# Set-up phase before batch 0 of the graph-attention kernel: weight-row products, bias constants and their loads, and the order of the batch-0 preparation on PE, ACT and DVE

A Trainium2 kernel in raw Bass, reviewed for correctness before it was run.

## The reference

~~~python
import numpy as np
import jax
import jax.numpy as jnp
def _softmax(x, axis=-1):
    return jax.nn.softmax(x, axis=axis)
def _gelu(x):
    return jax.nn.gelu(x, approximate=True)
def _silu(x):
    return jax.nn.silu(x)
def _sigmoid(x):
    return jax.nn.sigmoid(x)
def _layernorm(x, axis=-1, eps=1e-05):
    m = jnp.mean(x, axis=axis, keepdims=True)
    v = jnp.var(x, axis=axis, keepdims=True)
    return (x - m) / jnp.sqrt(v + eps)
def _scatter_add(tgt, idx, src, axis=0):
    return tgt.at[idx].add(src)
def _segment_sum(src, seg, n):
    return jax.ops.segment_sum(src, seg, n)
kernel_name = 'mk_adj_resnorm_d1_adj_r2_8eed48'
def setup_inputs(seed: int=0):
    np.random.seed(seed)
    _w = jnp.asarray
    def _rec_inputs():
        import jax
        import jax.numpy as jnp
        _gk = jax.random.key(seed)
        x = -0.0005207 + 1.001 * jax.random.normal(jax.random.fold_in(_gk, 1), (16, 512, 128), jnp.float32)
        _a = jax.random.bernoulli(jax.random.fold_in(_gk, 2), 0.015625, (16, 512, 512))
        _af = _a.astype(jnp.float32)
        adj = _af
        return (x, adj)
    x, adj = _rec_inputs()
    def _L0_gnn_setup():
        import jax, jax.numpy as jnp
        import numpy as np
        DIM = 128
        HEADS = 8
        BS = 8
        N = 512
        NEG = -1000000000.0
        key = jax.random.key(seed)
        ks = jax.random.split(key, 8)
        feats = jax.random.normal(ks[0], (BS, N, DIM), dtype=jnp.float32)
        adj_mat = (jax.random.uniform(ks[1], (BS, N, N)) < 0.1).astype(jnp.float32)
        s = 1.0 / np.sqrt(DIM)
        fc_w = jax.random.normal(ks[2], (DIM, DIM * HEADS), dtype=jnp.float32) * s
        fc_b = jnp.zeros((DIM * HEADS,), dtype=jnp.float32)
        q_w = jax.random.normal(ks[3], (DIM, 1), dtype=jnp.float32) * s
        q_b = jnp.zeros((1,), dtype=jnp.float32)
        k_w = jax.random.normal(ks[4], (DIM, 1), dtype=jnp.float32) * s
        k_b = jnp.zeros((1,), dtype=jnp.float32)
        fp_w = jax.random.normal(ks[5], (DIM * HEADS, DIM), dtype=jnp.float32) * (1.0 / np.sqrt(DIM * HEADS))
        fp_b = jnp.zeros((DIM,), dtype=jnp.float32)
        return {'feats': feats, 'adj_mat': adj_mat, 'fc_w': fc_w, 'fc_b': fc_b, 'q_w': q_w, 'q_b': q_b, 'k_w': k_w, 'k_b': k_b, 'fp_w': fp_w, 'fp_b': fp_b}
    _L0_gnn_all = _L0_gnn_setup()
    _L0_gnn_in = {k: v for k, v in _L0_gnn_all.items() if k in ('fc_w', 'fc_b', 'q_w', 'q_b', 'k_w', 'k_b', 'fp_w', 'fp_b')}
    del _L0_gnn_all
    return {'x': x, 'adj': adj, 'L0_gnn_fc_w': _L0_gnn_in['fc_w'], 'L0_gnn_fc_b': _L0_gnn_in['fc_b'], 'L0_gnn_q_w': _L0_gnn_in['q_w'], 'L0_gnn_q_b': _L0_gnn_in['q_b'], 'L0_gnn_k_w': _L0_gnn_in['k_w'], 'L0_gnn_k_b': _L0_gnn_in['k_b'], 'L0_gnn_fp_w': _L0_gnn_in['fp_w'], 'L0_gnn_fp_b': _L0_gnn_in['fp_b']}
def reference(x, adj, L0_gnn_fc_w, L0_gnn_fc_b, L0_gnn_q_w, L0_gnn_q_b, L0_gnn_k_w, L0_gnn_k_b, L0_gnn_fp_w, L0_gnn_fp_b):
    import jax
    import jax.numpy as jnp
    def _L0_gnn_ref(feats, adj_mat, fc_w, fc_b, q_w, q_b, k_w, k_b, fp_w, fp_b):
        import jax, jax.numpy as jnp
        import numpy as np
        DIM = 128
        HEADS = 8
        BS = 8
        N = 512
        NEG = -1000000000.0
        bs, n, dim = feats.shape
        feat_proj = (feats @ fc_w + fc_b).reshape(bs, n, HEADS, dim).transpose(0, 2, 1, 3)
        q = feat_proj @ q_w + q_b
        k = feat_proj @ k_w + k_b
        logits = q + jnp.swapaxes(k, -1, -2)
        masked = logits + (1.0 - adj_mat[:, None]) * NEG
        masked = jax.nn.leaky_relu(masked, negative_slope=0.01)
        attn = jax.nn.softmax(masked, axis=-1)
        out = attn @ feat_proj
        out = out.transpose(0, 2, 1, 3).reshape(bs, n, HEADS * dim)
        out = out @ fp_w + fp_b + feats
        return jax.nn.sigmoid(out)
    x = _layernorm(x + _L0_gnn_ref(x, adj, L0_gnn_fc_w, L0_gnn_fc_b, L0_gnn_q_w, L0_gnn_q_b, L0_gnn_k_w, L0_gnn_k_b, L0_gnn_fp_w, L0_gnn_fp_b), axis=-1)
    return x
_drawn_inputs = setup_inputs
def setup_inputs(seed=0):
    import zlib
    import numpy as np
    out = dict(_drawn_inputs(seed))
    spreads = {'L0_gnn_fc_b': (0.0, 0.458), 'L0_gnn_fp_b': (0.0, 0.478)}
    factors = {'L0_gnn_q_w': 3.061}
    for name, (base, spread) in spreads.items():
        noise = np.random.default_rng([zlib.crc32(name.encode()), seed]).standard_normal(out[name].shape)
        drawn = base * np.exp(spread * noise) if base else spread * noise
        out[name] = jnp.asarray(drawn.astype(out[name].dtype))
    for name, factor in factors.items():
        out[name] = (out[name] * factor).astype(out[name].dtype)
    return out
~~~

## The kernel before

This version passed the check below.

~~~python
import math
from contextlib import ExitStack
import concourse.bass as bass
from concourse import mybir
def graph_attention_resnorm(nc, x, adj, fc_w, fc_b, q_w, q_b, k_w, k_b, fp_w, fp_b, out):
    F32 = mybir.dt.float32
    BF16 = mybir.dt.bfloat16
    ALU = mybir.AluOpType
    ACT = mybir.ActivationFunctionType
    AX = mybir.AxisListType
    BATCHES, N, D = x.shape
    H = fc_w.shape[1] // D
    P = 128
    NC = N // P
    HALF = H // 2
    GU = NC * 2
    SLOPE = 0.01
    EPS = 1e-5
    FLOOR = 2.0 ** -60
    LOG_FLOOR = -60 * math.log(2.0)
    S_MAX = 1e38
    TINY = 1e-30
    ROWS = 48
    K0 = 32
    COLS = D + 1
    NT = 2
    NP = 4
    AHEAD = 2
    FIRST = 2
    assert P == D and H + H <= 16 and BATCHES % 2 == 0
    ctx = ExitStack()
    with ctx:
        def sb(name, shape, dtype=F32):
            return ctx.enter_context(nc.sbuf_tensor(name, shape, dtype))
        def pb(name, shape, dtype=F32):
            return ctx.enter_context(nc.psum_tensor(name, shape, dtype))
        def sem(name):
            return ctx.enter_context(nc.semaphore(name))
        W = [sb(f"W{n}", [P, NC, N]) for n in range(NP)]
        ident = sb("ident", [P, P])
        ones = sb("ones", [P, P])
        minus_half = sb("minus_half", [P, NC])
        fcw = sb("fcw", [P, H, D])
        fpw = sb("fpw", [P, H, D])
        wT = W[0][:].rearrange("p a b -> p (a b)")[:, 0:H * D].rearrange("p (h d) -> p h d", h=H)
        ident_bf = sb("ident_bf", [P, P], BF16)
        q_bc = sb("q_bc", [P, D])
        k_bc = sb("k_bc", [P, D])
        products = W[1][:].rearrange("p a b -> p (a b)")[:, 0:4 * D].rearrange("p (n d) -> p n d", n=4)
        fcb_rows = sb("fcb_rows", [H, D])
        fcb_cols = sb("fcb_cols", [P, H])
        fpb_row = sb("fpb_row", [1, D])
        const_row = sb("const_row", [1, D])
        qb_col = sb("qb_col", [H, 1])
        kb_col = sb("kb_col", [H, 1])
        row_const = sb("row_const", [H, 5])
        w_rows = sb("w_rows", [P, ROWS])
        row_scale = sb("row_scale", [ROWS, 1])
        row_negscale = sb("row_negscale", [ROWS, 1])
        row_shift = sb("row_shift", [ROWS, 1])
        row_bias = sb("row_bias", [ROWS, 1])
        V = sb("V", [P, H, D])
        v_sum = sb("v_sum", [P, D])
        out_const = sb("out_const", [P, D])
        x_in = [sb(f"x_in{q}", [P, NC, D]) for q in range(2)]
        adj_in = [sb(f"adj_in{q}", [P, NC, N]) for q in range(2)]
        xT = [sb(f"xT{q}", [P, N]) for q in range(2)]
        adjT = [sb(f"adjT{q}", [P, NC, N], BF16) for q in range(2)]
        R_bc = [sb(f"R_bc{q}", [P, H, N]) for q in range(2)]
        G = [sb(f"G{q}", [P, NC, H, COLS]) for q in range(2)]
        BS = [sb(f"BS{q}", [P, NC, 16]) for q in range(2)]
        x_const = [sb(f"x_const{q}", [P, NC, D]) for q in range(2)]
        x_half = [sb(f"x_half{q}", [P, NC, D]) for q in range(2)]
        mean_out = [sb(f"mean_out{q}", [P, D]) for q in range(2)]
        acc = [sb(f"acc{q}", [P, NC, D]) for q in range(2)]
        result = [sb(f"result{q}", [P, NC, D]) for q in range(2)]
        x_sum = sb("x_sum", [P, 1])
        x_mean_bc = sb("x_mean_bc", [P, P])
        k_max = sb("k_max", [ROWS, 1])
        q_kmax = sb("q_kmax", [H, 1])
        row_exp = sb("row_exp", [P, N])
        R_rows = sb("R_rows", [H, N])
        tanh_z = sb("tanh_z", [P, NC, D])
        y = sb("y", [P, NC, D])
        bn = sb("bn", [P, NC, 6])
        mean_var = sb("mean_var", [P, NC, 2])
        var_eps = sb("var_eps", [P, NC])
        rstd = sb("rstd", [P, NC])
        mean_rstd = sb("mean_rstd", [P, NC])
        empty_row = sb("empty_row", [P, NC])
        row_sum = sb("row_sum", [P, NC])
        row_inv = sb("row_inv", [P, NC])
        RS = sb("RS", [P, NT, NC, N])
        R_dram = nc.dram_tensor("R_dram", [2, H, N], F32, kind="Internal").ap()
        ps_head = [pb(f"ps_head{n}", [P, 2, 512]) for n in range(2)]
        ps_proj = [pb(f"ps_proj{n}", [P, 512]) for n in range(2)]
        ps_misc = pb("ps_misc", [P, 512])
        ps_adj = pb("ps_adj", [P, 512], BF16)
        def head_out(g, cols):
            v = ps_head[g % 2][:, :, 0:2 * COLS].rearrange("p a (c m) -> p a c m", m=COLS)
            return v[:, :, :, cols]
        s_fcw = [sem(f"fc_w_loaded{n}") for n in range(2)]
        s_qk = sem("q_k_weights_loaded")
        s_fcb = sem("fc_b_loaded")
        s_bias_in = sem("other_biases_loaded")
        s_fpw = sem("fp_w_loaded")
        s_ident = sem("ident_steps")
        s_set = sem("setup_vector_steps")
        s_wt_ps = sem("wT_in_psum")
        s_wt = sem("wT_copied")
        s_cols_ps = sem("fcb_cols_in_psum")
        s_cols = sem("fcb_cols_ready")
        s_wrows = sem("w_rows_ready")
        s_v_ps = sem("v_in_psum")
        s_v = sem("v_ready")
        s_vsum = sem("v_sum_ready")
        s_const_ps = sem("out_const_in_psum")
        s_constrow = sem("const_row_ready")
        s_x = [sem(f"x_loaded{q}") for q in range(2)]
        s_adj = [sem(f"adj_loaded{q}") for q in range(2)]
        s_rst = sem("R_rows_stored")
        s_rbc = [[sem(f"R_broadcast{q}_{part}") for part in range(2)] for q in range(2)]
        s_out = [sem(f"out_stored{q}") for q in range(2)]
        s_xt_ps = sem("xT_in_psum")
        s_xt = sem("xT_ready")
        s_rows_ps = sem("rows_in_psum")
        s_kmax = sem("k_max_steps")
        s_bias = sem("row_bias_ready")
        s_exp = sem("row_exp_ready")
        s_clamp = sem("R_rows_ready")
        s_bs_ps = sem("bs_in_psum")
        s_bs = sem("bs_ready")
        s_adj_ps = sem("adjT_in_psum")
        s_adjt = sem("adjT_ready")
        s_proj_ps = sem("proj_in_psum")
        s_proj = sem("proj_ready")
        s_proj0 = sem("batch_0_odd_proj_ready")
        s_xmean = sem("x_mean_ready")
        s_mean_ps = sem("mean_out_in_psum")
        s_mean = sem("mean_out_ready")
        s_xconst = sem("x_const_ready")
        s_xhalf = sem("x_half_ready")
        s_rs = sem("rs_tiles_ready")
        s_w = sem("weight_tiles_ready")
        s_head = sem("head_in_psum")
        s_norm = sem("head_added")
        s_sum = sem("row_sum_steps")
        s_z = sem("z_ready")
        s_tanh = sem("tanh_ready")
        s_y = sem("y_steps")
        s_aggr = sem("mean_var_ready")
        s_var = sem("variance_ready")
        s_rstd = sem("rstd_ready")
        s_shift = sem("mean_rstd_ready")
        s_res = sem("result_ready")
        x_v = x.rearrange("b (c p) d -> b p c d", p=P)
        adj_v = adj.rearrange("b (c p) n -> b p c n", p=P)
        out_v = out.rearrange("b (c p) d -> b p c d", p=P)
        def number(b):
            return b[1] * 2 + b[0]
        def after(b, n=1):
            k = b[0] + n
            return (k % 2, b[1] + k // 2)
        def is_loop(v):
            return not isinstance(v, int)
        def is_batch(b, n):
            return not is_loop(b[1]) and number(b) == n
        def up_to(b, per_batch, n):
            return b[1] * (2 * per_batch) + (b[0] * per_batch + n)
        def wait(eng, s, b, per_batch, n):
            count = up_to(b, per_batch, n)
            if is_loop(count) or count > 0:
                eng.wait_ge(s, count)
        def batches(eng, body):
            body((0, 0))
            with eng.Fori(0, BATCHES // 2 - 1) as i:
                body((1, i))
                body((0, i + 1))
            body((1, BATCHES // 2 - 1))
        block = ctx.enter_context(nc.Block())
        @block.sync
        def _(sp):
            for n in range(2):
                heads = slice(HALF * n, HALF * (n + 1))
                sp.dma_start(fcw[:, heads, :],
                             fc_w.rearrange("c (h d) -> c h d", h=H)[:, heads, :]).then_inc(s_fcw[n], 16)
                if n == 0:
                    sp.dma_start(q_bc[:], q_w.rearrange("d a -> a d").broadcast_to([P, D])).then_inc(s_qk, 16)
                    sp.dma_start(k_bc[:], k_w.rearrange("d a -> a d").broadcast_to([P, D])).then_inc(s_qk, 16)
            sp.dma_start(x_in[0][:], x_v[0]).then_inc(s_x[0], 16)
            sp.dma_start(fcb_rows[:], fc_b.rearrange("(h d) -> h d", h=H)).then_inc(s_fcb, 16)
            sp.dma_start(qb_col[:], q_b.rearrange("(a n) -> a n", a=1).broadcast_to([H, 1])).then_inc(s_bias_in, 16)
            sp.dma_start(kb_col[:], k_b.rearrange("(a n) -> a n", a=1).broadcast_to([H, 1])).then_inc(s_bias_in, 16)
            sp.dma_start(fpw[:], fp_w.rearrange("(h d) n -> d h n", h=H)).then_inc(s_fpw, 16)
            sp.dma_start(fpb_row[:], fp_b.rearrange("(a n) -> a n", a=1)).then_inc(s_bias_in, 16)
            sp.dma_start(adj_in[0][:], adj_v[0]).then_inc(s_adj[0], 16)
            sp.dma_start(x_in[1][:], x_v[1]).then_inc(s_x[1], 16)
            sp.dma_start(adj_in[1][:], adj_v[1]).then_inc(s_adj[1], 16)
            def spread_R(b):
                q = b[0]
                wait(sp, s_clamp, b, 1, 1)
                sp.dma_start(R_dram[q], R_rows[:]).then_inc(s_rst, 16)
                wait(sp, s_rst, b, 16, 16)
                wait(sp, s_rs, b, H * NC, -H * NC)
                for part, heads in enumerate((slice(0, FIRST), slice(FIRST, H))):
                    src = R_dram[q:q + 1, heads, :].rearrange("a h n -> a (h n)")
                    src = src.broadcast_to([P, (heads.stop - heads.start) * N])
                    sp.dma_start(R_bc[q][:, heads, :].rearrange("p h n -> p (h n)"),
                                 src).then_inc(s_rbc[q][part], 16)
            def load(b):
                q = b[0]
                wait(sp, s_xt, b, 1, -1)
                wait(sp, s_xconst, b, 1, -1)
                wait(sp, s_xhalf, b, 1, -1)
                sp.dma_start(x_in[q][:], x_v[number(b)]).then_inc(s_x[q], 16)
                wait(sp, s_adjt, b, NC, -NC)
                sp.dma_start(adj_in[q][:], adj_v[number(b)]).then_inc(s_adj[q], 16)
            def store(b):
                wait(sp, s_res, b, 1, 1)
                sp.dma_start(out_v[number(b)], result[b[0]][:]).then_inc(s_out[b[0]], 16)
            def body(b):
                if is_loop(b[1]) or number(b) + 2 < BATCHES:
                    load(after(b, 2))
                if not is_batch(b, BATCHES - 1):
                    spread_R(after(b))
                if not is_batch(b, 0):
                    store(after(b, -1))
            spread_R((0, 0))
            body((0, 0))
            with sp.Fori(0, BATCHES // 2 - 2) as i:
                body((1, i))
                body((0, i + 1))
            for n in range(BATCHES - 3, BATCHES):
                body((n % 2, n // 2))
            store((1, BATCHES // 2 - 1))
            for q in range(2):
                sp.wait_ge(s_out[q], 16 * (BATCHES // 2))
        @block.gpsimd
        def _(pool):
            pool.memset(ident[:], 0.0).then_inc(s_ident, 1)
            pool.memset(minus_half[:], -0.5).then_inc(s_ident, 1)
            pool.memset(row_exp[:], 0.0).then_inc(s_ident, 1)
            pool.wait_ge(s_ident, 3)
            pool.affine_select(out=ident[:], in_=ident[:], compare_op=ALU.not_equal, fill=1.0, base=0,
                               pattern=[[-1, P]], channel_multiplier=1).then_inc(s_ident, 1)
            def body(b):
                wait(pool, s_var, b, 1, 1)
                wait(pool, s_res, b, 1, 0)
                if is_loop(b[1]) or b[1] > 0:
                    pool.wait_ge(s_out[b[0]], b[1] * 16)
                pool.tensor_tensor(rstd[:], var_eps[:], minus_half[:], ALU.pow).then_inc(s_rstd, 1)
            body((0, 0))
            body((1, 0))
            with pool.Fori(0, BATCHES // 2 - 1) as i:
                body((0, i + 1))
                body((1, i + 1))
        @block.scalar
        def _(act):
            def wt_copy(n):
                act.wait_ge(s_wt_ps, n + 1)
                act.activation(wT[:, HALF * n:HALF * (n + 1), :],
                               ps_proj[n][:].rearrange("p (h d) -> p h d", h=HALF), ACT.Copy).then_inc(s_wt, 1)
            def v_copy():
                act.wait_ge(s_v_ps, 1)
                act.activation(V[:, 0:HALF, :], ps_head[1][:, 0, :].rearrange("p (h d) -> p h d", h=HALF),
                               ACT.Copy).then_inc(s_v, 1)
            def xt_copy(b):
                wait(act, s_xt_ps, b, 1, 1)
                wait(act, s_xmean, b, 1, 0)
                act.activation(xT[b[0]][:], ps_misc[:], ACT.Copy, accum_out=x_sum[:]).then_inc(s_xt, 1)
            def adj_copy(b, jc):
                wait(act, s_adj_ps, b, NC, jc + 1)
                act.activation(adjT[b[0]][:, jc, :], ps_adj[:], ACT.Copy).then_inc(s_adjt, 1)
            def rows_exp(b):
                wait(act, s_bias, b, 1, 1)
                if is_batch(b, 0):
                    act.wait_ge(s_ident, 4)
                wait(act, s_clamp, b, 1, 0)
                wait(act, s_bs_ps, b, 1, 0)
                act.activation(row_exp[0:ROWS, :], ps_misc[0:ROWS, :], ACT.Exp, bias=row_bias[:],
                               scale=row_scale[:]).then_inc(s_exp, 1)
            def proj_copy(b, u):
                jc, half = u // 2, u % 2
                if u == 0:
                    wait(act, s_bs, b, 1, 1)
                wait(act, s_proj_ps, b, GU, u + 1)
                for k in range(HALF):
                    h = HALF * half + k
                    a = act.activation(G[b[0]][:, jc, h, 0:D], ps_proj[u % 2][:, k * D:(k + 1) * D], ACT.Copy,
                                       scale=BS[b[0]][:, jc, h:h + 1])
                a.then_inc(s_proj, 2 if is_batch(b, 0) else 1)
            def mean_copy(b):
                wait(act, s_mean_ps, b, 1, 1)
                act.activation(mean_out[b[0]][:], ps_misc[:, 0:D], ACT.Copy).then_inc(s_mean, 1)
            def rs_tiles(b, h, chunks=range(NC)):
                q = b[0]
                if h in (0, FIRST) and 0 in chunks:
                    act.wait_ge(s_rbc[q][h // FIRST], b[1] * 16 + 16)
                if h == 0 and 0 in chunks:
                    wait(act, s_bs, b, 1, 1)
                for jc in chunks:
                    wait(act, s_w, b, H * NC, (h - NT) * NC + jc + 1)
                    act.activation(RS[:, h % NT, jc, :], R_bc[q][:, h, :], ACT.Copy,
                                   scale=BS[q][:, jc, H + h:H + h + 1]).then_inc(s_rs, 1)
            def x_half_of(b):
                q = b[0]
                act.wait_ge(s_x[q], b[1] * 16 + 16)
                wait(act, s_y, b, 2, -3)
                act.activation(x_half[q][:], x_in[q][:], ACT.Copy, bias=0.5).then_inc(s_xhalf, 1)
            def tanh(b):
                wait(act, s_z, b, 1, 1)
                act.activation(tanh_z[:], acc[b[0]][:], ACT.Tanh, scale=0.5).then_inc(s_tanh, 1)
            def normalize(b):
                wait(act, s_shift, b, 1, 1)
                for ic in range(NC):
                    a = act.activation(result[b[0]][:, ic, :], y[:, ic, :], ACT.Identity,
                                       bias=mean_rstd[:, ic:ic + 1], scale=rstd[:, ic:ic + 1])
                a.then_inc(s_res, 1)
            def prepare(b, slot):
                if slot == 1:
                    adj_copy(b, 0)
                    rows_exp(b)
                if slot == 2:
                    adj_copy(b, 1)
                if slot == 3:
                    proj_copy(b, 0)
                    proj_copy(b, 1)
                if slot == 4:
                    proj_copy(b, 2)
                    proj_copy(b, 3)
                    adj_copy(b, 2)
                if slot == 5:
                    proj_copy(b, 4)
                    proj_copy(b, 5)
                    adj_copy(b, 3)
                if slot == 6:
                    proj_copy(b, 6)
                    proj_copy(b, 7)
                if slot == 7:
                    x_half_of(b)
                    mean_copy(b)
            def body(b):
                final = is_batch(b, BATCHES - 1)
                for h in range(H):
                    ahead = (b, h + AHEAD) if h + AHEAD < H else (after(b), h + AHEAD - H)
                    if h == 0 and not final:
                        rs_tiles(*ahead, range(0, NC // 2))
                        xt_copy(after(b))
                        rs_tiles(*ahead, range(NC // 2, NC))
                    elif h + AHEAD < H or not final:
                        rs_tiles(*ahead)
                    if not is_batch(b, 0):
                        if h == 0:
                            tanh(after(b, -1))
                        if h == 6:
                            normalize(after(b, -1))
                    if not final:
                        prepare(after(b), h)
            wt_copy(0)
            wt_copy(1)
            xt_copy((0, 0))
            x_half_of((0, 0))
            v_copy()
            rows_exp((0, 0))
            adj_copy((0, 0), 0)
            proj_copy((0, 0), 0)
            adj_copy((0, 0), 1)
            proj_copy((0, 0), 2)
            adj_copy((0, 0), 2)
            adj_copy((0, 0), 3)
            proj_copy((0, 0), 4)
            rs_tiles((0, 0), 0)
            mean_copy((0, 0))
            proj_copy((0, 0), 6)
            for h in range(1, AHEAD):
                rs_tiles((0, 0), h)
            batches(act, body)
            last = (1, BATCHES // 2 - 1)
            tanh(last)
            normalize(last)
        @block.tensor
        def _(pe):
            pe.wait_ge(s_ident, 4)
            for n in range(2):
                pe.wait_ge(s_fcw[n], 16)
                for k in range(HALF):
                    t = pe.transpose(ps_proj[n][:, k * D:(k + 1) * D], fcw[:, HALF * n + k, :], ident[:])
                t.then_inc(s_wt_ps, 1)
            def folded_weights():
                pe.wait_ge(s_wt, 2)
                pe.wait_ge(s_fpw, 16)
                for n in range(2):
                    for k in range(HALF):
                        h = HALF * n + k
                        m = pe.matmul(ps_head[1][:, n, k * D:(k + 1) * D], wT[:, h, :], fpw[:, h, :],
                                      start=True, stop=True)
                    m.then_inc(s_v_ps, 1)
            def output_constant():
                pe.wait_ge(s_fcb, 16)
                pe.transpose(ps_head[0][:, 1, 0:H], fcb_rows[:], ident[0:H, 0:H]).then_inc(s_cols_ps, 1)
                pe.wait_ge(s_cols, 1)
                for h in range(H):
                    m = pe.matmul(ps_head[0][0:1, 0, 0:D], fcb_cols[:, h:h + 1], fpw[:, h, :], start=h == 0,
                                  stop=h == H - 1)
                m.then_inc(s_const_ps, 1)
            def spread_constant():
                pe.wait_ge(s_constrow, 1)
                pe.matmul(ps_head[0][:, 1, 0:D], ones[0:1, :], const_row[:], start=True,
                          stop=True).then_inc(s_const_ps, 1)
            def xt(b):
                q = b[0]
                pe.wait_ge(s_x[q], b[1] * 16 + 16)
                wait(pe, s_mean, b, 1, 0)
                for c in range(NC):
                    t = pe.transpose(ps_misc[:, c * P:(c + 1) * P], x_in[q][:, c, :], ident[:])
                t.then_inc(s_xt_ps, 1)
            def rows(b):
                if is_batch(b, 0):
                    pe.wait_ge(s_wrows, 1)
                wait(pe, s_xt, b, 1, 1)
                pe.matmul(ps_misc[0:ROWS, :], w_rows[:], xT[b[0]][:], start=True, stop=True).then_inc(s_rows_ps, 1)
            def adj_t(b, jc):
                q = b[0]
                if jc == 0:
                    pe.wait_ge(s_adj[q], b[1] * 16 + 16)
                wait(pe, s_adjt, b, NC, jc)
                upper = adj_in[q][:].bitcast(BF16).rearrange("p c (n t) -> p c n t", t=2)
                for ic in range(NC):
                    t = pe.transpose(ps_adj[:, ic * P:(ic + 1) * P], upper[:, ic, jc * P:(jc + 1) * P, 1],
                                     ident_bf[:])
                t.then_inc(s_adj_ps, 1)
            def bs(b):
                wait(pe, s_exp, b, 1, 1)
                for c in range(NC):
                    t = pe.transpose(ps_misc[:, c * P:(c + 1) * P], row_exp[:, c * P:(c + 1) * P], ident[:])
                t.then_inc(s_bs_ps, 1)
            def proj(b, u):
                jc, half = u // 2, u % 2
                if is_batch(b, 0) and u == 0:
                    pe.wait_ge(s_v, 2)
                if is_batch(b, 0) and u > 1:
                    pe.wait_ge(*((s_proj, u) if u % 2 == 0 else (s_proj0, u // 2)))
                if not is_batch(b, 0):
                    wait(pe, s_proj, b, GU, u - 1)
                pe.matmul(ps_proj[u % 2][:], xT[b[0]][:, jc * P:(jc + 1) * P],
                          V[:, HALF * half:HALF * (half + 1), :], start=True, stop=True).then_inc(s_proj_ps, 1)
            def mean(b):
                if is_batch(b, 0):
                    pe.wait_ge(s_vsum, 1)
                wait(pe, s_xmean, b, 1, 1)
                wait(pe, s_bs, b, 1, 1)
                pe.matmul(ps_misc[:, 0:D], x_mean_bc[:], v_sum[:], start=True, stop=True).then_inc(s_mean_ps, 1)
            def prepare(b, slot):
                if slot == 0:
                    adj_t(b, 0)
                if slot == 1:
                    adj_t(b, 1)
                if slot == 2:
                    proj(b, 0)
                    proj(b, 1)
                if slot == 3:
                    proj(b, 2)
                    proj(b, 3)
                    adj_t(b, 2)
                if slot == 4:
                    proj(b, 4)
                    proj(b, 5)
                    adj_t(b, 3)
                if slot == 5:
                    proj(b, 6)
                    proj(b, 7)
                if slot == 6:
                    mean(b)
            def head(b, h, chunks=range(NC)):
                if h == 0 and 0 in chunks:
                    wait(pe, s_proj, b, GU, GU)
                    if is_batch(b, 0):
                        pe.wait_ge(s_proj0, GU // 2)
                        pe.wait_ge(s_constrow, 2)
                if 0 in chunks:
                    wait(pe, s_norm, b, H, h - 1)
                for ic in chunks:
                    for jc in range(NC):
                        if ic == 0:
                            wait(pe, s_w, b, H * NC, h * NC + jc + 1)
                        o = (ic % 2) * COLS
                        m = pe.matmul(ps_head[h % 2][:, ic // 2, o:o + COLS],
                                      W[h % NP][:, jc, ic * P:(ic + 1) * P], G[b[0]][:, jc, h, :],
                                      start=jc == 0, stop=jc == NC - 1)
                if NC - 1 in chunks:
                    m.then_inc(s_head, 1)
            def body(b):
                final = is_batch(b, BATCHES - 1)
                if not final:
                    xt(after(b))
                for h in range(H):
                    if h in (0, 2) and not final:
                        head(b, h, range(0, NC // 2))
                        (rows, bs)[h // 2](after(b))
                        head(b, h, range(NC // 2, NC))
                    else:
                        head(b, h)
                    if not final:
                        prepare(after(b), h)
            xt((0, 0))
            rows((0, 0))
            folded_weights()
            bs((0, 0))
            adj_t((0, 0), 0)
            proj((0, 0), 0)
            proj((0, 0), 1)
            adj_t((0, 0), 1)
            proj((0, 0), 2)
            adj_t((0, 0), 2)
            proj((0, 0), 3)
            adj_t((0, 0), 3)
            proj((0, 0), 4)
            output_constant()
            proj((0, 0), 5)
            proj((0, 0), 6)
            mean((0, 0))
            proj((0, 0), 7)
            spread_constant()
            batches(pe, body)
        @block.vector
        def _(dve):
            steps = [0]
            def step(ins):
                steps[0] += 1
                ins.then_inc(s_set, 1)
                dve.wait_ge(s_set, steps[0])
            step(dve.memset(ones[:], 1.0))
            step(dve.memset(w_rows[:], 0.0))
            step(dve.memset(row_bias[:], 0.0))
            step(dve.memset(row_scale[:], 0.0))
            step(dve.memset(row_scale[0:H, :], SLOPE - 1.0))
            step(dve.memset(row_scale[K0:K0 + 2 * H, :], SLOPE - 1.0))
            step(dve.memset(row_scale[K0:K0 + H, :], 1.0))
            step(dve.tensor_scalar(row_negscale[:], row_scale[:], -1.0, None, ALU.mult))
            step(dve.memset(row_shift[K0:K0 + 2 * H, :], LOG_FLOOR))
            step(dve.memset(row_shift[K0:K0 + H, :], -LOG_FLOOR))
            dve.wait_ge(s_ident, 4)
            step(dve.tensor_copy(ident_bf[:], ident[:]))
            dve.wait_ge(s_qk, 2 * 16)
            for h in range(H):
                if h % HALF == 0:
                    dve.wait_ge(s_fcw[h // HALF], 16)
                for n, (vec, row) in enumerate(((q_bc, 0), (k_bc, K0))):
                    step(dve.scalar_tensor_tensor(out=products[:, (2 * h + n) % 4, :], in0=fcw[:, h, :], scalar=1.0,
                                                  in1=vec[:], op0=ALU.mult, op1=ALU.mult,
                                                  accum_out=w_rows[:, row + h:row + h + 1]))
            dve.tensor_copy(w_rows[:, K0 + H:K0 + 2 * H], w_rows[:, K0:K0 + H]).then_inc(s_wrows, 1)
            dve.wait_ge(s_fcb, 16)
            for n, vec in enumerate((q_bc, k_bc)):
                ins = dve.scalar_tensor_tensor(out=products[0:H, n, :], in0=fcb_rows[:], scalar=1.0, in1=vec[0:H, :],
                                               op0=ALU.mult, op1=ALU.mult, accum_out=row_const[:, n:n + 1])
            step(ins)
            step(dve.tensor_tensor(row_const[:, 2:3], row_const[:, 0:1], row_const[:, 1:2], ALU.add))
            dve.wait_ge(s_bias_in, 3 * 16)
            step(dve.tensor_tensor(row_const[:, 3:4], qb_col[:], kb_col[:], ALU.add))
            step(dve.tensor_tensor(row_const[:, 3:4], row_const[:, 2:3], row_const[:, 3:4], ALU.add))
            step(dve.tensor_scalar(row_const[:, 4:5], row_const[:, 3:4], SLOPE - 1.0, None, ALU.mult))
            def v_copy():
                dve.wait_ge(s_v_ps, 2)
                dve.tensor_copy(V[:, HALF:H, :],
                                ps_head[1][:, 1, :].rearrange("p (h d) -> p h d", h=HALF)).then_inc(s_v, 1)
            def proj_copy(u):
                jc, heads = u // 2, slice(HALF, H)
                dve.wait_ge(s_bs, 1)
                dve.wait_ge(s_proj_ps, u + 1)
                dve.tensor_tensor(G[0][:, jc, heads, 0:D], ps_proj[1][:].rearrange("p (h d) -> p h d", h=HALF),
                                  BS[0][:, jc, heads].unsqueeze(2).broadcast_to([P, HALF, D]),
                                  ALU.mult).then_inc(s_proj0, 1)
            def v_sum_of():
                dve.wait_ge(s_v, 2)
                dve.tensor_reduce(v_sum[:], V[:].rearrange("p h d -> p d h"), AX.X, ALU.add).then_inc(s_vsum, 1)
            def fc_b_columns():
                dve.wait_ge(s_cols_ps, 1)
                dve.tensor_copy(fcb_cols[:], ps_head[0][:, 1, 0:H]).then_inc(s_cols, 1)
            def output_constant():
                dve.wait_ge(s_const_ps, 1)
                dve.tensor_tensor(const_row[:], ps_head[0][0:1, 0, 0:D], fpb_row[:], ALU.add).then_inc(s_constrow, 1)
            def spread_constant():
                dve.wait_ge(s_const_ps, 2)
                dve.tensor_copy(out_const[:], ps_head[0][:, 1, 0:D]).then_inc(s_constrow, 1)
                dve.wait_ge(s_constrow, 2)
            def row_bias_of(b):
                wait(dve, s_mean_ps, b, 1, 0)
                wait(dve, s_xt, b, 1, 1)
                dve.tensor_scalar(x_mean_bc[:], ones[:], x_sum[:], 1.0 / N, ALU.mult, ALU.mult).then_inc(s_xmean, 1)
                wait(dve, s_rows_ps, b, 1, 1)
                wait(dve, s_exp, b, 1, 0)
                dve.tensor_reduce(k_max[K0:K0 + 2 * H, :], ps_misc[K0:K0 + 2 * H, :], AX.X,
                                  ALU.max).then_inc(s_kmax, 1)
                wait(dve, s_kmax, b, 2, 1)
                dve.tensor_scalar(row_bias[K0:K0 + 2 * H, :], k_max[K0:K0 + 2 * H, :],
                                  row_negscale[K0:K0 + 2 * H, :], row_shift[K0:K0 + 2 * H, :], ALU.mult, ALU.add)
                dve.tensor_copy(q_kmax[:], k_max[K0:K0 + H, :]).then_inc(s_kmax, 1)
                wait(dve, s_kmax, b, 2, 2)
                dve.tensor_scalar(row_bias[0:H, :], q_kmax[:], SLOPE - 1.0, row_const[:, 4:5],
                                  ALU.mult, ALU.add).then_inc(s_bias, 1)
            def clamp(b):
                wait(dve, s_exp, b, 1, 1)
                wait(dve, s_rst, b, 16, 0)
                dve.tensor_scalar(R_rows[:], row_exp[0:H, :], 1.0, None, ALU.min).then_inc(s_clamp, 1)
            def bs_copy(b):
                q = b[0]
                wait(dve, s_bs_ps, b, 1, 1)
                wait(dve, s_rs, b, H * NC, -H * NC)
                wait(dve, s_head, b, H, -H)
                v = ps_misc[:].rearrange("p (c r) -> p c r", r=P)
                dve.tensor_copy(G[q][:, :, :, D], v[:, :, K0:K0 + H])
                dve.tensor_scalar(BS[q][:], v[:, :, K0:K0 + 2 * H], S_MAX, None, ALU.min).then_inc(s_bs, 1)
            def residual(b):
                q = b[0]
                dve.wait_ge(s_x[q], b[1] * 16 + 16)
                dve.tensor_tensor(x_const[q][:], x_in[q][:], out_const[:].unsqueeze(1).broadcast_to([P, NC, D]),
                                  ALU.add).then_inc(s_xconst, 1)
            def weights(b, h):
                q = b[0]
                wait(dve, s_head, b, H, h - NP + 1)
                for jc in range(NC):
                    if h == 0:
                        wait(dve, s_adjt, b, NC, jc + 1)
                    wait(dve, s_rs, b, H * NC, h * NC + jc + 1)
                    dve.scalar_tensor_tensor(out=W[h % NP][:, jc, :], in0=RS[:, h % NT, jc, :],
                                             scalar=FLOOR, in1=adjT[q][:, jc, :],
                                             op0=ALU.max, op1=ALU.mult).then_inc(s_w, 1)
            def add_head(b, h):
                q = b[0]
                wait(dve, s_head, b, H, h + 1)
                wait(dve, s_sum, b, 2 * H, 2 * h)
                sums = head_out(h, slice(D, D + 1))
                dst = row_sum[:].rearrange("p (a c m) -> p a c m", a=2, m=1)
                if h == 0:
                    wait(dve, s_z, b, 1, 0)
                    dve.tensor_scalar(empty_row[:].rearrange("p (a c m) -> p a c m", a=2, m=1), sums, 0.0, None,
                                      ALU.is_equal)
                dve.tensor_scalar(dst, sums, TINY, None, ALU.max).then_inc(s_sum, 1)
                wait(dve, s_sum, b, 2 * H, 2 * h + 1)
                dve.reciprocal(row_inv[:], row_sum[:]).then_inc(s_sum, 1)
                wait(dve, s_sum, b, 2 * H, 2 * h + 2)
                if h == 0:
                    wait(dve, s_xconst, b, 1, 1)
                else:
                    wait(dve, s_norm, b, H, h)
                for ic in range(NC):
                    v = head_out(h, slice(0, D))[:, ic // 2, ic % 2, :]
                    base = x_const[q] if h == 0 else acc[q]
                    n = dve.scalar_tensor_tensor(out=acc[q][:, ic, :], in0=v, scalar=row_inv[:, ic:ic + 1],
                                                 in1=base[:, ic, :], op0=ALU.mult, op1=ALU.add)
                if h == H - 1:
                    n.then_inc(s_norm, 1)
                    wait(dve, s_norm, b, H, H)
                    wait(dve, s_mean, b, 1, 1)
                    for ic in range(NC):
                        n = dve.scalar_tensor_tensor(out=acc[q][:, ic, :], in0=mean_out[q][:],
                                                     scalar=empty_row[:, ic:ic + 1], in1=acc[q][:, ic, :],
                                                     op0=ALU.mult, op1=ALU.add)
                    n.then_inc(s_z, 1)
                else:
                    n.then_inc(s_norm, 1)
            def statistics(b):
                q = b[0]
                wait(dve, s_xhalf, b, 1, 1)
                wait(dve, s_tanh, b, 1, 1)
                wait(dve, s_res, b, 1, 0)
                dve.scalar_tensor_tensor(out=y[:], in0=tanh_z[:], scalar=0.5, in1=x_half[q][:], op0=ALU.mult,
                                         op1=ALU.add).then_inc(s_y, 1)
                wait(dve, s_y, b, 2, 1)
                for ic in range(NC):
                    n = dve.bn_stats(bn[:, ic, :], y[:, ic, :])
                n.then_inc(s_y, 1)
            def variance(b):
                for ic in range(NC):
                    n = dve.bn_aggr(mean_var[:, ic, :], bn[:, ic, :])
                n.then_inc(s_aggr, 1)
                wait(dve, s_aggr, b, 1, 1)
                dve.tensor_scalar(var_eps[:], mean_var[:, :, 1], EPS, None, ALU.add).then_inc(s_var, 1)
            def shift(b):
                wait(dve, s_rstd, b, 1, 1)
                dve.scalar_tensor_tensor(out=mean_rstd[:], in0=mean_var[:, :, 0], scalar=-1.0, in1=rstd[:],
                                         op0=ALU.mult, op1=ALU.mult).then_inc(s_shift, 1)
            def prepare(b, slot):
                if slot == 2:
                    clamp(b)
                    bs_copy(b)
                if slot == 5:
                    residual(b)
            def body(b):
                final = is_batch(b, BATCHES - 1)
                for h in range(H):
                    if h == 4 and not is_batch(b, 0):
                        wait(dve, s_y, after(b, -1), 2, 2)
                    if h + AHEAD < H:
                        weights(b, h + AHEAD)
                    elif not final:
                        weights(after(b), h + AHEAD - H)
                    if not final:
                        prepare(after(b), h)
                    add_head(b, h)
                    if h == 0 and not final:
                        row_bias_of(after(b))
                    if not is_batch(b, 0):
                        if h == 3:
                            statistics(after(b, -1))
                        if h == 4:
                            variance(after(b, -1))
                        if h == 5:
                            shift(after(b, -1))
            row_bias_of((0, 0))
            clamp((0, 0))
            v_copy()
            bs_copy((0, 0))
            v_sum_of()
            proj_copy(1)
            proj_copy(3)
            fc_b_columns()
            proj_copy(5)
            output_constant()
            proj_copy(7)
            spread_constant()
            residual((0, 0))
            for h in range(AHEAD):
                weights((0, 0), h)
            batches(dve, body)
            last = (1, BATCHES // 2 - 1)
            statistics(last)
            wait(dve, s_y, last, 2, 2)
            variance(last)
            shift(last)
_INS = ["x", "adj", "L0_gnn_fc_w", "L0_gnn_fc_b", "L0_gnn_q_w", "L0_gnn_q_b", "L0_gnn_k_w", "L0_gnn_k_b",
        "L0_gnn_fp_w", "L0_gnn_fp_b"]
def kernel(**inputs):
    import numpy as np
    import concourse.bacc as bacc
    from concourse.bass_utils import run_bass_kernel_spmd
    nc = bacc.Bacc("TRN2", target_bir_lowering=False, num_devices=1)
    arrays, args = {}, []
    for name in _INS:
        a = np.ascontiguousarray(inputs[name])
        arrays[f"in_{name}"] = a
        args.append(nc.dram_tensor(f"in_{name}", a.shape, mybir.dt.from_np(a.dtype), kind="ExternalInput").ap())
    shape = inputs["x"].shape
    args.append(nc.dram_tensor("out", shape, mybir.dt.from_np(np.dtype("float32")), kind="ExternalOutput").ap())
    graph_attention_resnorm(nc, *args)
    r = run_bass_kernel_spmd(nc, [arrays], core_ids=[0])
    return r.results[0]["out"]
~~~

## The change

The change shortens the stretch before the first batch. The weight-row products go back to back into separate scratch slots instead of waiting after each one, and the small bias loads move from the SP queue to the GpSimd queue. For batch 0 the adjacency copies out of PSUM move from ACT to DVE. The projections, constant matmuls and first weight tiles are re-interleaved so that PE, ACT and DVE wait less on each other.

~~~diff
--- before.py
+++ after.py
@@ -45,11 +45,12 @@
         wT = W[0][:].rearrange("p a b -> p (a b)")[:, 0:H * D].rearrange("p (h d) -> p h d", h=H)
         ident_bf = sb("ident_bf", [P, P], BF16)
         q_bc = sb("q_bc", [P, D])
         k_bc = sb("k_bc", [P, D])
-        products = W[1][:].rearrange("p a b -> p (a b)")[:, 0:4 * D].rearrange("p (n d) -> p n d", n=4)
+        products = W[1][:].rearrange("p a b -> p (a b)").rearrange("p (n d) -> p n d", d=D)
         fcb_rows = sb("fcb_rows", [H, D])
         fcb_cols = sb("fcb_cols", [P, H])
+        fcb_products = sb("fcb_products", [H, 2, D])
         fpb_row = sb("fpb_row", [1, D])
         const_row = sb("const_row", [1, D])
         qb_col = sb("qb_col", [H, 1])
         kb_col = sb("kb_col", [H, 1])
@@ -187,13 +188,9 @@
                 if n == 0:
                     sp.dma_start(q_bc[:], q_w.rearrange("d a -> a d").broadcast_to([P, D])).then_inc(s_qk, 16)
                     sp.dma_start(k_bc[:], k_w.rearrange("d a -> a d").broadcast_to([P, D])).then_inc(s_qk, 16)
             sp.dma_start(x_in[0][:], x_v[0]).then_inc(s_x[0], 16)
-            sp.dma_start(fcb_rows[:], fc_b.rearrange("(h d) -> h d", h=H)).then_inc(s_fcb, 16)
-            sp.dma_start(qb_col[:], q_b.rearrange("(a n) -> a n", a=1).broadcast_to([H, 1])).then_inc(s_bias_in, 16)
-            sp.dma_start(kb_col[:], k_b.rearrange("(a n) -> a n", a=1).broadcast_to([H, 1])).then_inc(s_bias_in, 16)
             sp.dma_start(fpw[:], fp_w.rearrange("(h d) n -> d h n", h=H)).then_inc(s_fpw, 16)
-            sp.dma_start(fpb_row[:], fp_b.rearrange("(a n) -> a n", a=1)).then_inc(s_bias_in, 16)
             sp.dma_start(adj_in[0][:], adj_v[0]).then_inc(s_adj[0], 16)
             sp.dma_start(x_in[1][:], x_v[1]).then_inc(s_x[1], 16)
             sp.dma_start(adj_in[1][:], adj_v[1]).then_inc(s_adj[1], 16)
             def spread_R(b):
@@ -242,8 +239,12 @@
             pool.memset(row_exp[:], 0.0).then_inc(s_ident, 1)
             pool.wait_ge(s_ident, 3)
             pool.affine_select(out=ident[:], in_=ident[:], compare_op=ALU.not_equal, fill=1.0, base=0,
                                pattern=[[-1, P]], channel_multiplier=1).then_inc(s_ident, 1)
+            pool.dma_start(fcb_rows[:], fc_b.rearrange("(h d) -> h d", h=H)).then_inc(s_fcb, 16)
+            pool.dma_start(qb_col[:], q_b.rearrange("(a n) -> a n", a=1).broadcast_to([H, 1])).then_inc(s_bias_in, 16)
+            pool.dma_start(kb_col[:], k_b.rearrange("(a n) -> a n", a=1).broadcast_to([H, 1])).then_inc(s_bias_in, 16)
+            pool.dma_start(fpb_row[:], fp_b.rearrange("(a n) -> a n", a=1)).then_inc(s_bias_in, 16)
             def body(b):
                 wait(pool, s_var, b, 1, 1)
                 wait(pool, s_res, b, 1, 0)
                 if is_loop(b[1]) or b[1] > 0:
@@ -359,20 +360,15 @@
             wt_copy(0)
             wt_copy(1)
             xt_copy((0, 0))
             x_half_of((0, 0))
+            rows_exp((0, 0))
             v_copy()
-            rows_exp((0, 0))
-            adj_copy((0, 0), 0)
-            proj_copy((0, 0), 0)
-            adj_copy((0, 0), 1)
-            proj_copy((0, 0), 2)
-            adj_copy((0, 0), 2)
-            adj_copy((0, 0), 3)
-            proj_copy((0, 0), 4)
+            for u in (0, 2, 4):
+                proj_copy((0, 0), u)
             rs_tiles((0, 0), 0)
+            proj_copy((0, 0), 6)
             mean_copy((0, 0))
-            proj_copy((0, 0), 6)
             for h in range(1, AHEAD):
                 rs_tiles((0, 0), h)
             batches(act, body)
             last = (1, BATCHES // 2 - 1)
@@ -505,23 +501,19 @@
             xt((0, 0))
             rows((0, 0))
             folded_weights()
             bs((0, 0))
-            adj_t((0, 0), 0)
             proj((0, 0), 0)
             proj((0, 0), 1)
-            adj_t((0, 0), 1)
-            proj((0, 0), 2)
-            adj_t((0, 0), 2)
-            proj((0, 0), 3)
-            adj_t((0, 0), 3)
-            proj((0, 0), 4)
             output_constant()
-            proj((0, 0), 5)
-            proj((0, 0), 6)
+            adj_t((0, 0), 0)
+            for u in range(2, 5):
+                proj((0, 0), u)
+                adj_t((0, 0), u - 1)
+            spread_constant()
+            for u in range(5, GU):
+                proj((0, 0), u)
             mean((0, 0))
-            proj((0, 0), 7)
-            spread_constant()
             batches(pe, body)
         @block.vector
         def _(dve):
             steps = [0]
@@ -541,30 +533,38 @@
             step(dve.memset(row_shift[K0:K0 + H, :], -LOG_FLOOR))
             dve.wait_ge(s_ident, 4)
             step(dve.tensor_copy(ident_bf[:], ident[:]))
             dve.wait_ge(s_qk, 2 * 16)
-            for h in range(H):
-                if h % HALF == 0:
-                    dve.wait_ge(s_fcw[h // HALF], 16)
+            def row_weights(h):
                 for n, (vec, row) in enumerate(((q_bc, 0), (k_bc, K0))):
-                    step(dve.scalar_tensor_tensor(out=products[:, (2 * h + n) % 4, :], in0=fcw[:, h, :], scalar=1.0,
-                                                  in1=vec[:], op0=ALU.mult, op1=ALU.mult,
-                                                  accum_out=w_rows[:, row + h:row + h + 1]))
+                    ins = dve.scalar_tensor_tensor(out=products[:, 2 * h + n, :], in0=fcw[:, h, :], scalar=1.0,
+                                                   in1=vec[:], op0=ALU.mult, op1=ALU.mult,
+                                                   accum_out=w_rows[:, row + h:row + h + 1])
+                return ins
+            dve.wait_ge(s_fcw[0], 16)
+            for h in range(HALF):
+                row_weights(h)
+            dve.wait_ge(s_fcw[1], 16)
+            for h in range(HALF, H):
+                ins = row_weights(h)
+            step(ins)
             dve.tensor_copy(w_rows[:, K0 + H:K0 + 2 * H], w_rows[:, K0:K0 + H]).then_inc(s_wrows, 1)
             dve.wait_ge(s_fcb, 16)
             for n, vec in enumerate((q_bc, k_bc)):
-                ins = dve.scalar_tensor_tensor(out=products[0:H, n, :], in0=fcb_rows[:], scalar=1.0, in1=vec[0:H, :],
+                ins = dve.scalar_tensor_tensor(out=fcb_products[:, n, :], in0=fcb_rows[:], scalar=1.0, in1=vec[0:H, :],
                                                op0=ALU.mult, op1=ALU.mult, accum_out=row_const[:, n:n + 1])
-            step(ins)
-            step(dve.tensor_tensor(row_const[:, 2:3], row_const[:, 0:1], row_const[:, 1:2], ALU.add))
             dve.wait_ge(s_bias_in, 3 * 16)
-            step(dve.tensor_tensor(row_const[:, 3:4], qb_col[:], kb_col[:], ALU.add))
-            step(dve.tensor_tensor(row_const[:, 3:4], row_const[:, 2:3], row_const[:, 3:4], ALU.add))
-            step(dve.tensor_scalar(row_const[:, 4:5], row_const[:, 3:4], SLOPE - 1.0, None, ALU.mult))
+            step(dve.tensor_tensor(row_const[:, 2:3], qb_col[:], kb_col[:], ALU.add))
+            step(dve.tensor_tensor(row_const[:, 3:4], row_const[:, 0:1], row_const[:, 1:2], ALU.add))
+            step(dve.tensor_scalar(row_const[:, 4:5], row_const[:, 3:4], row_const[:, 2:3], SLOPE - 1.0,
+                                   ALU.add, ALU.mult))
             def v_copy():
                 dve.wait_ge(s_v_ps, 2)
                 dve.tensor_copy(V[:, HALF:H, :],
                                 ps_head[1][:, 1, :].rearrange("p (h d) -> p h d", h=HALF)).then_inc(s_v, 1)
+            def adj_copy(jc):
+                dve.wait_ge(s_adj_ps, jc + 1)
+                dve.tensor_copy(adjT[0][:, jc, :], ps_adj[:]).then_inc(s_adjt, 1)
             def proj_copy(u):
                 jc, heads = u // 2, slice(HALF, H)
                 dve.wait_ge(s_bs, 1)
                 dve.wait_ge(s_proj_ps, u + 1)
@@ -711,18 +711,23 @@
             row_bias_of((0, 0))
             clamp((0, 0))
             v_copy()
             bs_copy((0, 0))
+            fc_b_columns()
             v_sum_of()
             proj_copy(1)
+            adj_copy(0)
+            adj_copy(1)
+            output_constant()
             proj_copy(3)
-            fc_b_columns()
+            adj_copy(2)
+            adj_copy(3)
+            spread_constant()
             proj_copy(5)
-            output_constant()
+            weights((0, 0), 0)
             proj_copy(7)
-            spread_constant()
             residual((0, 0))
-            for h in range(AHEAD):
+            for h in range(1, AHEAD):
                 weights((0, 0), h)
             batches(dve, body)
             last = (1, BATCHES // 2 - 1)
             statistics(last)
~~~

## The check

The check is the build for the chip, then a run in the instruction-level simulator with its race detector on. The run must end, and the outputs must be finite and agree with the reference within bounds. The ways it can end:

A. it passes
B. a data race: two accesses to the same memory (SBUF, PSUM or DRAM) that nothing orders, a PSUM bank conflict among them
C. a semaphore race: a wait that different increments can meet, or an increment or clear that is not ordered with a wait and can change what the wait sees
D. deadlock or hang: instructions wait on each other for ever, whether the build finds the cycle, the simulator stops, or the run times out
E. NaN or inf turns up in an output or on the way
F. wrong values: finite, but they differ from the reference by more than the check allows
G. a read of memory that was never written or still holds another tile's data, or an access out of bounds
H. the build refuses the kernel: no space, an operand or instruction that the hardware rules do not allow, or a check of the builder such as low-precision accumulation
I. the chip stops the program with an error

## The review, before the run

Only the set-up and batch 0's preparation change. The steady-state `body` functions are untouched, so the questions are the new order, the batch-0 counts and the removed waits.

**Removed DVE waits.** `row_weights` issues 16 `scalar_tensor_tensor` ops with one `step(ins)` after the last. W[1] holds 4·512 = 2048 floats, so `products` has 16 slots, and `2 * h + n` covers 0..15 once each. The `w_rows` columns 0..7 and 32..39 are distinct. The waited increment sits on the last op of an in-order engine. The old code relied on the same thing for its `fcb_rows` pair, where only the second op was stepped.

The two accumulations into `row_const[:, 0:1]` and `[:, 1:2]` are now covered by the step on the later `qb_col + kb_col` add, before column 3 reads them. Column 2 is stepped before its use as a pointer scalar. (c3 + c2)·(SLOPE−1) is the old value up to rounding. Pointer first and immediate second already occurs in the `x_mean_bc` op.

**Scratch aliasing.** `wT` lies in W[0], and `weights((0, 0), 0)` now runs earlier. It still follows DVE's `v_copy`, whose `dve.wait_ge(s_v_ps, 2)` means every folded-weight matmul has read `wT`. W[1] is rewritten only by DVE's `weights`, after the stepped products.

**Loads on GpSimd.** `s_fcb` gets 16; `s_bias_in` gets 3·16 and is waited at 48, the full total. PE and DVE both wait `s_fcb` before reading `fcb_rows`. `fpb_row` is covered by the 48. These are plain copies with no cast.

**`s_adjt`, the least trusted place.** It now has two producers: DVE for batch 0, ACT from batch 1.
- DVE gives 1..4. PE's `adj_t` for jc = 1, 2, 3 waits 1, 2, 3, so `ps_adj` is not overwritten during a copy.
- PE's batch-1 `adj_t` at jc = 0 waits 4. ACT's first `adj_copy` waits `s_adj_ps` ≥ 5, so ACT's increments follow all of DVE's.
- SP's reload of `adj_in[0]` waits 4, after DVE's last copy and hence after PE's reads.

**Deadlock trace.**
- PE runs rows, folded weights, bs, proj 0, proj 1, `output_constant`, adj 0, proj 2, adj 1, proj 3, adj 2, proj 4, adj 3, `spread_constant`, proj 5–7, mean.
- DVE's `fc_b_columns` comes right after `bs_copy`. It needs only proj 0/1 issued, which need `s_v` = 2 from the two V copies.
- `proj_copy(1)` gives `s_proj0` = 1 for proj 3; `proj_copy(3)` gives 2 for proj 5; `proj_copy(5)` gives 3 for proj 7.
- ACT copies 0, 2, 4 add 2 each, giving 2, 4, 6 for proj 2, 4, 6. Copy 6 brings it to 8 = GU.
- DVE's `output_constant` precedes its `adj_copy(2)`, so PE's `spread_constant` after adj 3 finds `s_constrow` = 1.
- `weights` 0 needs `rs_tiles` 0, which ACT issues after `proj_copy` 4. That needs only `s_bs` and SP's broadcast after `clamp`.
- `rs_tiles` 1 follows `mean_copy`. PE's mean follows proj 7, which needs DVE's `proj_copy(5)`, before `weights` 0. No cycle.
- ACT's `rows_exp` before `v_copy` needs `s_bias`, fed by PE's rows, ahead of the folded weights.

**PSUM banks.** `ps_misc` passes xT, rows, bs, mean through `s_xt`, `s_bias`/`s_exp`, `s_bs`, `s_mean`. `ps_head[0]` bank 1 goes PE, DVE, PE, DVE through `s_cols_ps`, `s_cols`/`s_constrow`, `s_const_ps`; head 0 waits `s_constrow` 2. `ps_head[1]` is free after `s_v` = 2. `ps_proj` reuse is counted above.

**Space and dtypes.** SBUF rises by 1 KiB to about 189 KiB per partition, under the roughly 208 KiB that the Trainium skill's SBUF page gives. DVE reading bf16 PSUM into bf16 SBUF is legal by the skill's PSUM page.

**Uninitialised data.** `row_bias`, `row_scale` and `w_rows` are still cleared first. `ident_bf` is written before `s_wrows`, which PE waits on.

A 93%, B 2%, C 1.5%, D 1%, E 0.3%, F 0.7%, G 0.5%, H 0.8%, I 0.2%.

Forecast: A

## The result

The version passed the check.

## Which parts matter

Each of these was run through the same check:

- the change without its part at lines 191 to 246 (from `sp.dma_start(fcb_rows[:], fc_b.rearrange("(h d) -> h d", h=H)).then_in`) of the kernel before: passed the check
- the change without its part at lines 509 to 551 (from `adj_t((0, 0), 0)`) of the kernel before: deadlocked ("DeadlockException: Deadlock detected! / simulate(): machine quiescent with 51 timeline(s) still parked — deadlock: /   core 0 I-1009: parked on DeviceAcquire { device: Engine { engine: PE, component: WAIT_STAGE }, role: OTHER, parts: DeviceParts { mask: 65535, mode: 0 } }")
- the change without its part at lines 567 to 724 (from `def proj_copy(u):`) of the kernel before: deadlocked ("DeadlockException: Deadlock detected! / simulate(): machine quiescent with 51 timeline(s) still parked — deadlock: /   core 0 I-1006: parked on DeviceAcquire { device: Engine { engine: PE, component: WAIT_STAGE }, role: OTHER, parts: DeviceParts { mask: 65535, mode: 0 } }")

## Why

The set-up passes because the PE and DVE orders fit each other, and each read that a removed wait guarded still follows a later wait.

**PE order against DVE order.** PE runs proj 0, proj 1, `output_constant()`, adj 0, proj 2, adj 1, proj 3, adj 2, proj 4, adj 3, `spread_constant()`. DVE runs `fc_b_columns()`, `v_sum_of()`, `proj_copy(1)`, `adj_copy(0)`, `adj_copy(1)`, `output_constant()`, `proj_copy(3)`, `adj_copy(2)`, `adj_copy(3)`, `spread_constant()`. Each DVE wait on PE in this stretch is met by PE work that does not need a later DVE step. Two left-out runs show how tight this is. The wait sites below are read from the code, because the message names only instruction numbers and the PE wait stage.

- **Part 509 to 551 left out.** PE keeps the old order: adj 0, proj 0, proj 1, adj 1, and `output_constant()` after proj 4. At adj 1, PE waits for `s_adjt` to reach 1. That increment is DVE's `adj_copy(0)`, which follows `fc_b_columns()`. DVE is held there on `dve.wait_ge(s_cols_ps, 1)`, whose increment sits in PE's `output_constant()`, behind adj 1. The run deadlocked. This part also takes in the row-weight loop, but the cycle needs only the PE order.
- **Part 567 to 724 left out.** DVE keeps `proj_copy(3)` before `fc_b_columns()`. PE stops in `output_constant()` at `pe.wait_ge(s_cols, 1)`, which only `fc_b_columns()` raises. DVE is held in `proj_copy(3)`, which needs `s_proj_ps` at 4, while proj 3 follows `output_constant()` on PE. The run deadlocked. Past that point DVE would also lack `adj_copy`, and ACT no longer copies batch 0's adjacency, so adj 1 would have no increment to meet its wait.

**`s_adjt` with two producers.** DVE gives counts 1 to 4 in batch 0. ACT's first copy waits for `s_adj_ps` to reach 5. PE gives that fifth increment only after `wait(pe, s_adjt, b, NC, jc)` for batch 1, which asks for 4. No ACT increment can therefore mix with DVE's. Without that chain, a PE wait on `s_adjt` could be met by the wrong engine.

**Products without a wait each.** Slots `2 * h + n` run from 0 to 15, and W[1] holds 2048 floats per partition, exactly 16 rows of 128. The `w_rows` columns are distinct. One `step(ins)` stands before the copy of the k columns. Keeping the old modulo-4 slots without the waits would have left rewrites of one slot with no wait between them (not run).

**Bias constants.** The two accumulations into `row_const` are followed by the stepped `qb_col` plus `kb_col` add, and only then read. Column 2 is stepped before it serves as a pointer scalar. The result is the old value up to rounding.

**Scratch reuse.** `weights((0, 0), 0)` overwrites W[0], where `wT` lived. It stands after DVE's `dve.wait_ge(s_v_ps, 2)`, so every matmul that reads `wT` has finished.

**Loads.** The change without the move to the GpSimd queue also passed, so the move is not what makes the set-up correct.

No run isolates the row-weight loop, the `row_const` rewrite, `fcb_products` or the new ACT order. The full version's pass covers them only together.

## On a chip

The Vector engine page says that a dependent read straight after a write on that engine can be stale without a semaphore. Here every dependent read follows a waited step, but one wait on the last of 16 accumulating instructions has to stand for all of them; that rests on the queue being in order, and no run on a chip is shown. The time saved by the reordering is not shown either.

## The review in hindsight

The review forecast A, and the version passed. The deciding step was the deadlock trace, which listed the PE order, placed DVE and ACT steps against it, and noted that `fc_b_columns` "comes right after `bs_copy`" and "needs only proj 0/1 issued". Both deadlocked left-out runs turn on that pairing: `output_constant()` early on PE and `fc_b_columns()` early on DVE.

The count for `s_adjt`, with ACT's first copy waiting at 5 and PE's batch-1 transpose at 4, also reads correctly from the code. The review called it the least trusted place. No run tests that chain. The left-out runs test the matching of PE and DVE order, where either side alone with its old order stops the program. The review showed that the new orders fit, but did not say that each depends on the other.

## What to carry to other kernels

When instructions on two in-order engines are reordered together, write both orders side by side and check for each wait that its increment does not sit behind another wait the first engine must serve. Here leaving out either the PE order or the DVE order deadlocked, so those two parts had to be taken together. When a semaphore gains a second producer and some wait on it asks for less than the full total, find what orders the two producers' increments, here the wait that keeps the second producer's first increment behind the first producer's last.
